# A change to a kernel

A Trainium2 kernel in raw Bass. Each change is traced through the code before it is run; then its result is given, and at the end why.

## The inputs

From the reference program:

~~~python
kernel_name = 'mk_prb_d1_jaxref_r8_417d11'
~~~

The reference program's inputs, by name, type and shape:

~~~text
L0_attn_x: float32 [32, 256, 128]
L0_attn_Wq: float32 [1024, 128]
L0_attn_Wk: float32 [1024, 128]
L0_attn_Wv: float32 [1024, 128]
L0_attn_Wg: float32 [8, 128]
L0_attn_bg: float32 [8]
L0_attn_Wdl: float32 [96, 128]
L0_attn_Lparam: float32 [8, 12]
L0_attn_Wo: float32 [128, 1024]
L0_attn_ln_g: float32 [128]
L0_attn_ln_b: float32 [128]
L0_ffn_rms_w: float32 [128]
L0_ffn_gate_w: float32 [8, 128]
L0_ffn_W1: float32 [8, 128, 512]
L0_ffn_b1: float32 [8, 512]
L0_ffn_W2: float32 [8, 512, 128]
L0_ffn_b2: float32 [8, 128]
~~~

## The kernel

This version passes the check below. Parts that the changes do not touch are left out, as marked.

~~~python
from contextlib import ExitStack
import concourse.bass as bass
import numpy as np
from concourse import mybir
ALU = mybir.AluOpType
ACT = mybir.ActivationFunctionType
F32 = mybir.dt.float32
F32R = mybir.dt.float32r
I32 = mybir.dt.int32
U32 = mybir.dt.uint32
BF16 = mybir.dt.bfloat16
F16 = mybir.dt.float16
AX_X = mybir.AxisListType.X
P = 128
NB, T, D = 32, 256, 128
H = 8
LV = 9
TW = 6
TA = -(-T // TW)
TP = TA * TW
NPL, NPG = 2, 3
NGS = 5
VR = TW * NPL * LV
GR = VR + NPG
KR = GR + TW
GP = 96
ZR = GP + H
E0 = (T - 1) // TW * TW
LW = E0 + P + TW - 1
G_SCALE = 2.0 ** 15
BIG = -30000.0
NT = NB * T // P
E, F = 8, 512
FT = F // P
# ... lines 35 to 41 stand in the diff
           "U0": 0, "U1": 1, "GT": 2, "U2": 0, "U3": 1, "T": 2, "Z0": 0, "Z1": 1, "DL": 2, "Z2": 0, "Z3": 1}
LEFT_BY_ACT = ("U1", "U3")
HALF = NB // 2
XW = D + 4
C_RMS = D
ST = NT + E
# ... lines 48 to 57 stand in the diff
def f16_bits(a):
# ... lines 59 to 75 left out
        "c_eid": bf16_bits(np.tile(np.arange(E, dtype=np.float32), (P, 1))), "c_kP": np.tile(P * np.arange(NT, dtype=np.float32), (P, 1)),
        "c_tile": np.tile(np.arange(ST, dtype=np.float32), (P, 1)),
        "c_ident": np.eye(P, dtype=np.float32),
    }
def build(nc, a, out):
    ctx = ExitStack()
    with ctx:
# ... lines 83 to 86 left out
        def sem(name):
            return ctx.enter_context(nc.semaphore(name))
        level = sb("level", [KR, LW], F16)
        ident = sb("ident", [P, P])
        before = sb("before", [P, P], BF16)
        allones = sb("allones", [P, P], BF16)
        eid = sb("eid", [P, E], BF16)
        kP = sb("kP", [P, NT])
        tileid = sb("tileid", [P, ST])
# ... lines 96 to 100 left out
        wlog = sb("wlog", [P, ZR])
        wlog_p = sb("wlog_p", [P, 2, ZR], F32R)
        zbias = sb("zbias", [ZR, 1])
        lng = sb("lng", [P, D])
        lnb = sb("lnb", [P, D])
        wstage = sb("wstage", [P, 4, H * D])
        w1 = wstage[:].rearrange("p a b -> p (a b)").rearrange("p (e f) -> p e f", e=E)
        w2 = sb("w2", [P, E, FT, D])
        m_p = sb("m_p", [P, 2, H, D], F32R)
        n_p = sb("n_p", [P, 2, H * D], F32R)
        gate = sb("gate", [P, P])
# ... lines 112 to 114 left out
        xn_all = sb("xn_all", [P, NT, XW])
# ... lines 116 to 119 left out
        shift = sb("shift", [P, NT])
# ... lines 121 to 124 left out
        logit = sb("logit", [P, NT * E])
# ... lines 126 to 143 left out
        base = sb("base", [P, 2, 4, D])
# ... lines 145 to 148 left out
        val = sb("val", [KR, H, TP], F16)
# ... lines 150 to 152 left out
        gsum = sb("gsum", [ZR, T])
        lnlam = sb("lnlam", [VC, TP])
        p2 = sb("p2", [VC, TW, NPL, TP], F16)
        pg = sb("pg", [ZR, NPG, T], F16)
        grest = sb("grest", [ZR, T])
# ... lines 158 to 165 left out
        orstd = sb("orstd", [P, 2])
# ... lines 167 to 173 stand in the diff
        hT = aflat[:, 0:2 * F].rearrange("p (k f) -> p k f", k=2)
        xfT = aflat[:, 1024:1024 + 2 * D].rearrange("p (k d) -> p k d", k=2)
        yb = got
        misc = psum("misc", [P, BANKS, 512])
        arg = psum("arg", [P, 2, H, 64])
        sc = psum("sc", [P, 2, 4, P])
        acc = psum("acc", [P, 4, D])
        arg_bank = [arg[:, k].rearrange("p h t -> p (h t)") for k in range(2)]
# ... lines 182 to 221 left out
        def used_before(b, r):
# ... lines 223 to 226 left out
            if b is None:
# ... lines 228 to 233 stand in the diff
            rows = whole[:, p * TP:p * TP + (TW - 1) * step + TP - TW + 1]
            return bass.AP(rows.tensor, rows.offset, [rows.ap[0], [step, TW], [TW, TA]])
        by_q = lnlam[:].rearrange("v (a q) -> v q a", q=TW)
        w_in = sem("w_in")
# ... lines 238 to 240 left out
        wstage_in = sem("wstage_in")
# ... lines 242 to 245 left out
        const_set = sem("const_set")
        gate_scaled = sem("gate_scaled")
        gate_summed = sem("gate_summed")
        gate_ready = sem("gate_ready")
# ... lines 250 to 252 left out
        rstd_done = sem("rstd_done")
        shift_step = sem("shift_step")
        qlog_done = sem("qlog_done")
        rms_done = sem("rms_done")
        logit_out = sem("logit_out")
# ... lines 258 to 262 left out
        score_done = sem("score_done")
# ... lines 264 to 271 stand in the diff
        rank_full = sem("rank_full")
# ... lines 273 to 280 stand in the diff
        xnb_done = sem("xnb_done")
# ... lines 282 to 290 left out
        scan_done = sem("scan_done")
        vhigh_done = sem("vhigh_done")
        part_step = sem("part_step")
        gpart_step = sem("gpart_step")
# ... lines 295 to 297 left out
        exp_done = sem("exp_done")
# ... lines 299 to 316 left out
        xT_done = sem("xT_done")
        h_full = sem("h_full")
        h_done = sem("h_done")
        yx_full = sem("yx_full")
        yx_done = sem("yx_done")
        x_in = [sem(f"x_in{c}") for c in range(4)]
        row_out = [sem(f"row_out{q}") for q in range(SENDS)]
        xs_in = [sem(f"xs_in{q}") for q in range(NS)]
# ... lines 325 to 328 left out
        x_dram = a["x"].rearrange("(n p) d -> p n d", p=P)
        out_dram = out.rearrange("(n p) d -> p n d", p=P)
        rows_dram = nc.dram_tensor("rows_by_slot", (ST * P, XW), F32, kind="Internal").ap()
        v_dram = nc.dram_tensor("values_by_level", (TW, NPL, VC, TP), F16, kind="Internal").ap()
        g_dram = nc.dram_tensor("gates_by_part", (NPG, H, T), F16, kind="Internal").ap()
# ... lines 334 to 364 stand in the diff
            def expert_weights(e):
                sp.dma_start(w1[:, bass.ds(e, 1), :].rearrange("p a f -> p (a f)"), a["w1"][:, bass.ds(F * e, F)]).then_inc(w1_in, 16)
                sp.dma_start(w2[:, bass.ds(e, 1)].rearrange("p a f d -> p (a f d)"), a["w2"][:, bass.ds(F * e, F)]).then_inc(w2_in, 16)
# ... lines 368 to 375 left out
            def store(b, i, k, half):
                if half:
                    sp.wait_ge(res_done, 2 * b - (NB - 2))
                    sp.dma_start(out_dram[:, bass.ds(2 * b, 2), :], base[:, k, 0:2, :]).then_inc(base_out[k], 16)
                    sp.dma_start(out_dram[:, bass.ds(2 * b - NB, 2), :], base[:, k, 2:4, :]).then_inc(base_out[k], 16)
                else:
                    sp.wait_ge(y_step, 3 * b + 3)
# ... lines 383 to 388 stand in the diff
                sp.wait_ge(gpart_step, NGS * c + NGS)
                sp.dma_start(g_dram.rearrange("p h t -> h p t"), pg[GP:ZR]).then_inc(vsent, 16)
                if not (isinstance(c, int) and c == 0):
                    sp.wait_ge(arg_full, 3 * c)
                sp.wait_ge(vsent, 32 * c + 32)
# ... lines 394 to 407 stand in the diff
                load_base(b + 1, 1 - k, loaded_half)
            value_rows(1)
# ... lines 410 to 412 left out
            body(2, 1, 0, False, False)
# ... lines 414 to 420 stand in the diff
            body(12, 6, 0, False, False)
# ... lines 422 to 431 stand in the diff
            def exchange(k, q, last):
                sp.wait_ge(yx_done, k + 1)
                sp.dma_start(y_tiles[:, bass.ds(k, 1), :], yb[:, q:q + 1, :]).then_inc(y_out[q], 16)
                if not last:
                    sp.wait_ge(xf_done, k + (NS + 1))
# ... lines 437 to 455 left out
        def _(pe):
# ... lines 457 to 460 left out
            def mn_products():
                pe.wait_ge(wstage_in, 16)
                for k in range(4):
# ... lines 464 to 470 stand in the diff
            def gate_mean():
# ... lines 472 to 499 stand in the diff
                left = used_before(b, r)
# ... lines 501 to 504 left out
            def r_turn(b, r, c):
                pe.wait_ge(xnb_done, c + 1)
                free_bank(b, r)
                for n in range(2):
                    mm = nc.tensor.transpose(misc[:, bank(b, r), n * P:(n + 1) * P], xnb[:, n], ident[:])
                mm.then_inc(misc_full, 1)
            def r_logits(b, r, k, turn):
                pe.wait_ge(misc_used, nth_left(b, turn) + 1)
                free_bank(b, r)
                three_passes(misc[0:ZR, bank(b, r), 0:T], lambda p: wlog_p[:, p, :], lambda p: xT_p[:, k, p, :]).then_inc(misc_full, 1)
            def r_z(b, k, part):
                for n in part:
                    r = f"Z{n}"
                    free_bank(b, r)
                    for q in range(2):
                        mm = three_passes(misc[:, bank(b, r), q * T:(q + 1) * T], lambda p: m_p[:, p, 2 * n + q, :],
                                          lambda p: xT_p[:, k, p, :])
                    mm.then_inc(misc_full, 1)
# ... lines 523 to 529 left out
            def r_gt(b, c):
                pe.wait_ge(scan_done, c + 1)
                free_bank(b, "GT")
                for n in range(2):
                    mm = nc.tensor.transpose(misc[:, bank(b, "GT"), n * ZR:(n + 1) * ZR], gsum[:, n * P:(n + 1) * P], ident[0:ZR, 0:ZR])
                mm.then_inc(misc_full, 1)
            def arguments(b, k, n, first):
                ks, qt = UNITS[n]
                if n == 0:
# ... lines 539 to 545 stand in the diff
                    for a in range(at // TW, -(-(at + 64) // TW)):
                        t, end = max(at, a * TW), min(at + 64, a * TW + TW)
                        x = E0 - (a * TW - ks * P)
                        mm = nc.tensor.matmul(arg[:, half, :, t - at:end - at], level[:, x:x + P], val[:, :, t:end],
# ... lines 550 to 560 left out
            def weigh(b, n, first, heads=range(H)):
                ks, qt = UNITS[n]
                if 0 in heads:
                    if n == 0 and not first:
                        pe.wait_ge(ln_step, 4 * b - 3)
                    if n == 0 and first:
                        pe.wait_ge(logit_out, 1)
                    pe.wait_ge(mult_done, 6 * b + (2 * n + 2))
                    pe.wait_ge(misc_used, nth_left(b, f"U{2 * ks}") + 1)
                    pe.wait_ge(u_copied, nth_left(b, f"U{2 * ks + 1}") + 1)
                for h in heads:
                    mm = nc.tensor.matmul(acc[:, qt, :], att[:, n, h, :], u[:, ks, h * D:(h + 1) * D],
                                          start=(h == 0 and n < 2), stop=(h == H - 1 and n != 1))
                if H - 1 in heads:
                    mm.then_inc(av_done, 1)
            def body(b, k, first=False, left=NB, seam=False):
                c, kn = b + 1, 1 - k
                rest = not (first or seam)
                one, two = left >= 1, left >= 2
                first_heads, last_heads = range(H // 2), range(H // 2, H)
# ... lines 581 to 583 left out
                scores(b, k, 0, first, (0,))
# ... lines 585 to 601 stand in the diff
                    r_logits(b, "DL", k, "T")
# ... lines 603 to 609 stand in the diff
            def experts():
# ... lines 611 to 624 left out
                def project(k, q):
# ... lines 626 to 628 left out
                    for t in range(FT):
                        pe.wait_ge(h_done, FT * k + (t + 1))
                        mm = nc.tensor.matmul(ybank[q % 2], hT[:, q % 2, t * P:(t + 1) * P],
                                              w2[:, bass.ds(e, 1), t, :].rearrange("p a d -> p (a d)"), start=(t == 0), stop=(t == FT - 1))
                    mm.then_inc(yx_full, 1)
                weigh(HALF - 1, 2, False)
                pe.wait_ge(w2_in, 16 * E)
                pe.wait_ge(tiles_known, 1)
# ... lines 637 to 661 stand in the diff
            body(HALF, 0, seam=True)
            body(HALF + 1, 1)
# ... lines 664 to 670 left out
        def _(act):
# ... lines 672 to 676 left out
            def deviations(n, at, count):
                act.wait_ge(stat_done, n + 1)
                t = bass.ds(at, count)
                nc.scalar.activation(lnv[:, t], dev[:, t], ACT.Ln, bias=consts[:, 0:1], scale=1.0 / D).then_inc(rlog_done, 1)
                act.wait_ge(rlog_done, n + 1)
                nc.scalar.activation(rstd[:, t], lnv[:, t], ACT.Exp, scale=-0.5).then_inc(rstd_done, 1)
            def rms(n, at, count):
                act.wait_ge(shift_step, 3 * n + 3)
                t = bass.ds(at, count)
                nc.scalar.activation(lnq[:, t], msq[:, t], ACT.Ln, bias=consts[:, 3:4], scale=1.0 / D).then_inc(qlog_done, 1)
                act.wait_ge(qlog_done, n + 1)
                nc.scalar.activation(xn_all[:, t, C_RMS], lnq[:, t], ACT.Exp, scale=-0.5).then_inc(rms_done, 1)
            def normal_rows(at, count):
                for j in range(count):
                    t = bass.ds(at + j, 1)
                    row = xn_all[:, t, 0:D].rearrange("p a d -> p (a d)")
# ... lines 693 to 709 stand in the diff
                act.wait_ge(misc_full, nth(b, r) + 1)
                nc.scalar.activation(zz[:], misc[0:ZR, bank(b, r), 0:T], ACT.Identity, bias=zbias[:]).then_inc(zz_done, 1)
# ... lines 712 to 726 left out
            def z_out(b, part):
                for n in part:
                    high(b, f"Z{n}", z_p[:, 0, 2 * n:2 * n + 2, :], misc[:, bank(b, f"Z{n}"), :].rearrange("p (h t) -> p h t", h=2))
# ... lines 730 to 747 left out
            def body(b, k, first=False, left=NB, early=False):
# ... lines 749 to 761 left out
                if one:
# ... lines 763 to 768 stand in the diff
                    z_out(b, (0, 1))
                if two:
# ... lines 771 to 777 stand in the diff
                if isinstance(b, int) and b == HALF - 2:
                    act.wait_ge(score_gap, 1)
                    nc.scalar.activation(logit[:], logit[:], ACT.Exp).then_inc(score_exp, 1)
            def experts():
                def silu(k, q):
# ... lines 783 to 786 left out
                    for t in range(FT):
                        nc.scalar.activation(hT[:, q % 2, t * P:(t + 1) * P], arg_bank[q % 2][:, t * P:(t + 1) * P], ACT.Silu,
                                             bias=b1t[:, bass.ds(e, 1), t]).then_inc(h_done, 1)
                nc.scalar.preload_act_table_set("silu_and_others")
                act.wait_ge(late_in, 32)
# ... lines 792 to 819 stand in the diff
                body(2 * i, 0, early=True)
# ... lines 821 to 830 left out
        def as_f32(ap):
            return ap.bitcast(F32)
        @block.vector
        def _(dve):
# ... lines 835 to 838 left out
            for dst, v in fills:
                nc.vector.memset(dst, v).then_inc(const_set, 1)
            def centre_gate():
                dve.wait_ge(gate_summed, 1)
# ... lines 843 to 849 stand in the diff
                    row = xn_all[:, bass.ds(at + j, 1), 0:D].rearrange("p a d -> p (a d)")
                    nc.vector.bn_stats(lnst[:, j, :], row).then_inc(lnr_step, 1)
                dve.wait_ge(lnr_step, base + count)
                nc.vector.tensor_tensor(diff, lnst[:, 0:count, 1], lnst[:, 0:count, 4], ALU.subtract).then_inc(lnr_step, 1)
                nc.vector.tensor_tensor(total, lnst[:, 0:count, 1:3], lnst[:, 0:count, 4:6], ALU.add).then_inc(lnr_step, 1)
                dve.wait_ge(lnr_step, base + count + 2)
                nc.vector.tensor_tensor(diff, diff, diff, ALU.mult).then_inc(lnr_step, 1)
                nc.vector.tensor_scalar(negmean[:, t], lnsum[:, 0:count, 0], -0.5, None, ALU.mult).then_inc(lnr_step, 1)
                dve.wait_ge(lnr_step, base + count + 4)
                nc.vector.scalar_tensor_tensor(out=dev[:, t], in0=diff, scalar=D / 4.0, in1=lnsum[:, 0:count, 1], op0=ALU.mult,
                                               op1=ALU.add).then_inc(stat_done, 1)
            def split_weights():
                dve.wait_ge(wlog_in, 32)
# ... lines 863 to 879 stand in the diff
            def turn(b, r, k):
                low(b, r, xT_p[:, k, 1, :], misc[:, bank(b, r), 0:T], xT_p[:, k, 0, :])
            def z_out(b, part):
                for n in part:
                    low(b, f"Z{n}", z_p[:, 1, 2 * n:2 * n + 2, :], misc[:, bank(b, f"Z{n}"), :].rearrange("p (h t) -> p h t", h=2),
                        z_p[:, 0, 2 * n:2 * n + 2, :])
# ... lines 886 to 898 left out
            def parts(c, first=False):
                dve.wait_ge(vhigh_done, c + 1)
                if not first:
                    dve.wait_ge(vsent, 32 * c)
                nc.vector.tensor_tensor(owned(1), by_q, owned(0), ALU.subtract).then_inc(part_step, 1)
# ... lines 904 to 949 left out
            def last_sum():
# ... lines 951 to 954 left out
                nc.vector.tensor_tensor(base[:, 1, 0:2, :], base[:, 1, 0:2, :], y[:], ALU.add).then_inc(last_step, 1)
            def twice(t):
                return t[:].rearrange("p (a d) -> p a d", a=1).broadcast_to([P, 2, D])
            def body(b, k, first=False, left=NB, stats=False, sorting=iter(())):
                c, kn = b + 1, 1 - k
# ... lines 960 to 967 stand in the diff
                if one:
# ... lines 969 to 983 left out
                if two:
# ... lines 985 to 990 stand in the diff
                def then(ins):
                    steps[0] += 1
                    ins.then_inc(sort_step, 1)
# ... lines 994 to 998 left out
                def over_t(row, n=NT):
                    return row.rearrange("p (a e) -> p a e", a=1).broadcast_to([P, n, E])
# ... lines 1001 to 1006 stand in the diff
                then(nc.vector.tensor_tensor(te(below[:]), te(logit[:]), over_e(top), ALU.subtract))
                yield
                then(nc.vector.tensor_scalar(lowest[:], below[:], 0.0, float(E), ALU.is_lt, ALU.mult))
                then(nc.vector.tensor_tensor(te(lowest[:]), te(lowest[:]), over_t(eid[:]), ALU.add))
# ... lines 1011 to 1016 stand in the diff
                    ins = nc.vector.tensor_tensor_scan(te(carry[:])[:, 1:NT + 1, e], ones128[:, 0:NT], te(count[:])[:, :, e], 0.0,
                                                       ALU.mult, ALU.add)
                    if e < E - 1:
                        ins.then_inc(sort_step, 1)
# ... lines 1021 to 1048 left out
            def scores_of_experts():
# ... lines 1050 to 1056 stand in the diff
                                        ALU.mult).then_inc(score_gap, 1)
                yield
                dve.wait_ge(score_exp, 1)
                nc.vector.tensor_reduce(top, te(logit[:]), AX_X, ALU.add).then_inc(score_step, 1)
# ... lines 1061 to 1063 left out
            def experts():
# ... lines 1065 to 1077 left out
                def output(k, q):
# ... lines 1079 to 1082 left out
                    nc.vector.tensor_tensor(yb[:, q, :], ybank[q % 2], b2row[:, bass.ds(e, 1), :].rearrange("p a d -> p (a d)"),
                                            ALU.add).then_inc(yx_done, 1)
                dve.wait_ge(w1_in, 16 * E)
                dve.wait_ge(late_in, 32)
# ... lines 1087 to 1104 stand in the diff
            body(2, 0, stats=True, sorting=sorting)
            body(3, 1, stats=True, sorting=sorting)
            with dve.Fori(2, STATS // 2) as i:
                body(2 * i, 0, stats=True)
                body(2 * i + 1, 1, stats=True)
# ... lines 1110 to 1116 stand in the diff
            experts()
# ... lines 1118 to 1127 left out
        def _(pool):
            def pair(t):
                return t[:].rearrange("p (a d) -> p a d", a=1).broadcast_to([P, 2, D])
            def shifts(n, at, count):
                pool.wait_ge(rstd_done, n + 1)
                carry_wait()
                t = bass.ds(at, count)
                nc.gpsimd.tensor_tensor(shift[:, t], negmean[:, t], rstd[:, t], ALU.mult).then_inc(shift_step, 1)
                nc.gpsimd.tensor_tensor(msq[:, t], dev[:, t], rstd[:, t], ALU.mult).then_inc(shift_step, 1)
                pool.wait_ge(shift_step, 3 * n + 2)
                carry_wait()
                nc.gpsimd.tensor_tensor(msq[:, t], msq[:, t], rstd[:, t], ALU.mult).then_inc(shift_step, 1)
                pool.wait_ge(shift_step, 3 * n + 3)
# ... lines 1141 to 1192 left out
            def finish(b, i, k, half):
# ... lines 1194 to 1201 left out
                if half:
# ... lines 1203 to 1208 left out
                    for n in range(2):
                        pool.wait_ge(scored, 2 * b - (NB - n - 1))
                        part = base[:, k, 2 * n:2 * n + 2, :]
                        nc.gpsimd.tensor_tensor(part, part, got[:, 2 * n:2 * n + 2, :], ALU.add).then_inc(res_done, 1)
            def body(b, i, k, half, first=False, more=True):
                if more:
                    pool.wait_ge(misc_full, nth(None if first else b - 1, "T1" if first else "T") + 1)
# ... lines 1216 to 1255 stand in the diff
                body(b, b // 2, b % 2, False)
            pool.wait_ge(score_done, 1)
            for q in range(NS):
                pool.wait_ge(y_out[q], 16 * (ST // NS))
            body(HALF, HALF // 2, 0, False)
            body(HALF + 1, HALF // 2, 1, True)
            with pool.Fori(HALF // 2 + 1, NB // 2 - 1) as i:
                body(2 * i, i, 0, True)
# ... lines 1264 to 1270 stand in the diff
    import concourse.bacc as _bacc
# ... lines 1272 to 1275 left out
    wlog = _np.zeros((D, ZR), _np.float32)
    wlog[:, :VC], wlog[:, GP:] = wdl.T, g["L0_attn_Wg"].T
    zbias = _np.zeros((ZR, 1), _np.float32)
# ... lines 1279 to 1285 stand in the diff
                         by_head(g["L0_attn_Wo"].T)]),
# ... lines 1287 to 1303 left out
~~~

## The check

Each version is built for the chip and then run in the instruction-level simulator with its race detector on. The run must end, and the outputs must be finite and agree with the reference within bounds. A version can fail by a data race, a semaphore race, a deadlock, NaN or inf, wrong values, a read of memory that it has not written, or a refusal by the build. The simulator fills memory that was never written with NaN and refuses most reads of bytes that still belong to an earlier tile.

## Change 1, to the kernel above

~~~diff
--- before.py
+++ after.py
@@ -35,7 +35,7 @@
 LAM_MIN = 2.0 ** -63
 UNITS = [(0, 0), (0, 1), (1, 1)]
 VC = H * LV
-PREPARE = ["T0", "DL0", "Z0", "Z1", "Z2", "Z3", "T1", "GT", "DL1"]
+PREPARE = ["T0", "DL0", "Z0", "Z1", "T1", "Z2", "Z3", "GT", "DL1"]
 BESIDE = ["U0", "U1", "GT", "U2", "U3", "T", "Z0", "Z1", "DL", "Z2", "Z3"]
 BANKS = 3
 BANK_OF = {"T0": 0, "DL0": 1, "T1": 2, "DL1": 1,
@@ -48,10 +48,12 @@
 GRP = 4
 NG = NT // GRP
 CONSTS = 17
-FIRST, STEP = 16, 4
+FIRST, STEP, EARLY = 16, 4, 4
 STATS = (NT - FIRST) // STEP
 READY = 8
-SENDS, SENT0 = 5, 3
+SENDS, SENT0 = 6, 4
+SEND_END = SENT0 - (-NT // SENDS)
+X_TILES = ((0, EARLY), (EARLY, FIRST), (FIRST, 40), (40, NT))
 NS = 4
 def bf16_bits(a):
     return (np.ascontiguousarray(a, np.float32).view(np.uint32) >> 16).astype(np.uint16)
@@ -167,7 +169,8 @@
         y = sb("y", [P, 2, D])
         eflat = expo[:].rearrange("p k h t -> p (k h t)")
         aflat = att[:].rearrange("p k h t -> p (k h t)")
-        stageT = [aflat[:, 512 * k:512 * k + 512] for k in range(2)]
+        turned_x = [t[:, 2048 * k:2048 * k + 2048] for t in (w2[:].rearrange("p e f d -> p (e f d)"), wstage[:].rearrange("p a b -> p (a b)"))
+                    for k in range(2)]
         xs = sb("xs", [P, NS, XW])
         xf = sb("xf", [P, 2, D])
         w1cur = sb("w1cur", [P, 2, F])
@@ -228,6 +231,8 @@
                 return None
             back = None if isinstance(b, int) and b == 0 else b - 1
             return back, next(other for other in reversed(rounds_of(back)) if BANK_OF[other] == BANK_OF[r])
+        def sent(q, end=SEND_END):
+            return len(range(q, min(NT, SENDS * (end - SENT0)), SENDS))
         def owned(p):
             whole = p2[:].rearrange("v q p t -> v (q p t)")
             step = NPL * TP + 1
@@ -264,8 +269,8 @@
         zero_set = sem("zero_set")
         late_in = sem("late_in")
         xn_done = sem("xn_done")
-        turned = sem("turned")
-        unturned = sem("unturned")
+        xT_in = [sem(f"xT_in{c}") for c in range(4)]
+        level_in = sem("level_in")
         logit_full = sem("logit_full")
         sort_step = sem("sort_step")
         onehot_done = sem("onehot_done")
@@ -273,8 +278,7 @@
         sorted_ = sem("sorted_")
         zeroed = sem("zeroed")
         mn_full = sem("mn_full")
-        n_high = sem("n_high")
-        mn_step = sem("mn_step")
+        mn_high = sem("mn_high")
         mn_used = sem("mn_used")
         wlog_step = sem("wlog_step")
         w1_in = sem("w1_in")
@@ -334,31 +338,30 @@
         y_dram = nc.dram_tensor("y_by_slot", (ST * P, D), F32, kind="Internal").ap()
         rows_tiles = rows_dram.rearrange("(n p) d -> p n d", p=P)
         y_tiles = y_dram.rearrange("(n p) d -> p n d", p=P)
-        XC = NT // 4
         block = ctx.enter_context(nc.Block())
-        W_IN = 9 * 16
+        W_IN = 7 * 16
         VROWS = 32
         @block.sync
         def _(sp):
-            def chunk(c):
-                sp.dma_start(xn_all[:, c * XC:(c + 1) * XC, 0:D], x_dram[:, c * XC:(c + 1) * XC, :]).then_inc(x_in[c], 16)
+            def tiles(c):
+                first, end = X_TILES[c]
+                sp.dma_start(xn_all[:, first:end, 0:D], x_dram[:, first:end, :]).then_inc(x_in[c], 16)
+            def columns(c):
+                sp.dma_start(turned_x[c], a["xT"][:, 2048 * c:2048 * c + 2048]).then_inc(xT_in[c], 16)
             def flat(t):
                 names = " ".join("abcd"[:len(t.shape) - 1])
                 return t[:] if len(t.shape) == 2 else t[:].rearrange(f"p {names} -> p ({names})")
+            tiles(0)
             for dst, name in ((ident[:], "c_ident"), (gate[:, 0:E], "gate"), (rmsw[:], "rmsw")):
                 sp.dma_start(dst, a[name]).then_inc(gate_in, 16)
-            chunk(0)
-            sp.dma_start(wstage[:], a["w4"].rearrange("k p d -> p k d")).then_inc(wstage_in, 16)
             for dst, name in ((wlog, "wlog"), (zbias, "zbias")):
                 sp.dma_start(dst[:], a[name]).then_inc(wlog_in, 16)
-            for c in range(1, 4):
-                chunk(c)
-            sp.dma_start(flat(level), a["c_level"].bitcast(F16)).then_inc(w_in, 16)
-            sp.dma_start(val[GR:KR].rearrange("p h t -> p (h t)"), a["c_causal"].bitcast(F16)).then_inc(w_in, 16)
-            for dst, name in ((kP, "c_kP"), (tileid, "c_tile"), (lng, "lng"), (lnb, "lnb")):
-                sp.dma_start(flat(dst), a[name]).then_inc(w_in, 16)
-            for dst, name in ((before, "c_before"), (allones, "c_all"), (eid, "c_eid")):
-                sp.dma_start(flat(dst), a[name].bitcast(BF16)).then_inc(w_in, 16)
+            columns(0)
+            sp.dma_start(wstage[:], a["w4"].rearrange("k p d -> p k d")).then_inc(wstage_in, 16)
+            columns(1)
+            sp.dma_start(flat(level), a["c_level"].bitcast(F16)).then_inc(level_in, 16)
+            sp.dma_start(val[GR:KR].rearrange("p h t -> p (h t)"), a["c_causal"].bitcast(F16)).then_inc(level_in, 16)
+            tiles(1)
             def zero_rows(b):
                 sp.dma_start(rows_tiles[:, b * ST // SENT0:(b + 1) * ST // SENT0, :],
                              rowst[:, 0:1, :].broadcast_to([P, ST // SENT0, XW])).then_inc(zeroed, 16)
@@ -383,6 +386,11 @@
                     for n in range(2):
                         sp.dma_start(out_dram[:, bass.ds(2 * b + n, 1), :], base[:, k, n:n + 1, :]).then_inc(base_out[k], 16)
                 sp.wait_ge(base_out[k], 32 * i + 32)
+            def first_rows():
+                for q in range(SENDS):
+                    sp.wait_ge(row_out[q], 16 * sent(q))
+                for q in range(NS):
+                    sp.dma_start(xs[:, q, :], rows_tiles[:, q, :]).then_inc(xs_in[q], 16)
             def value_rows(c):
                 sp.wait_ge(part_step, c + 1)
                 sp.dma_start(v_dram.rearrange("q p v t -> v (q p) t"), p2[:].rearrange("v q p t -> v (q p) t")).then_inc(vsent, 16)
@@ -394,14 +402,25 @@
                 sp.dma_start(val[0:VR].rearrange("r h t -> r (h t)"),
                              v_dram.rearrange("q p (l h) t -> (q p l) (h t)", h=H)).then_inc(vrows, 16)
                 sp.dma_start(val[VR:GR, :, 0:T], g_dram).then_inc(vrows, 16)
+            sp.wait_ge(const_set, CONSTS)
+            value_rows(0)
+            sp.wait_ge(mn_full, 4)
+            columns(2)
+            columns(3)
+            tiles(2)
+            for dst, name in ((kP, "c_kP"), (tileid, "c_tile"), (lng, "lng"), (lnb, "lnb")):
+                sp.dma_start(flat(dst), a[name]).then_inc(w_in, 16)
+            for dst, name in ((before, "c_before"), (allones, "c_all"), (eid, "c_eid")):
+                sp.dma_start(flat(dst), a[name].bitcast(BF16)).then_inc(w_in, 16)
             load_base(0, 0, False)
             load_base(1, 1, False)
-            sp.wait_ge(const_set, CONSTS)
-            value_rows(0)
+            tiles(3)
             def body(b, i, k, stored_half, loaded_half, weights=False):
                 value_rows(b + 1)
+                if isinstance(b, int) and b == HALF - 1:
+                    first_rows()
                 if weights:
-                    expert_weights(b - (SENT0 + 1))
+                    expert_weights(b - 4)
                 elif isinstance(b, int) and b < SENT0:
                     zero_rows(b)
                 store(b - 1, i - (1 - k), 1 - k, stored_half)
@@ -414,7 +433,7 @@
             body(3, 1, 1, False, False)
             for dst, name in ((b1t, "b1t"), (b2row, "b2row")):
                 sp.dma_start(flat(dst), a[name]).then_inc(late_in, 16)
-            sp.wait_ge(mn_full, 4)
+            sp.wait_ge(logit_full, NG)
             with sp.Fori(2, 6) as i:
                 body(2 * i, i, 0, False, False, weights=True)
                 body(2 * i + 1, i, 1, False, False, weights=True)
@@ -422,10 +441,6 @@
             body(13, 6, 1, False, False)
             body(HALF - 2, HALF // 2 - 1, 0, False, False)
             body(HALF - 1, HALF // 2 - 1, 1, False, True)
-            for q in range(SENDS):
-                sp.wait_ge(row_out[q], 16 * (HALF - SENT0 - (SENDS * (HALF - SENT0) - NT > SENDS - 1 - q)))
-            for q in range(NS):
-                sp.dma_start(xs[:, q, :], rows_tiles[:, q, :]).then_inc(xs_in[q], 16)
             for q in range(NS):
                 sp.wait_ge(xf_done, q + 1)
                 sp.dma_start(xs[:, q, :], rows_tiles[:, NS + q, :]).then_inc(xs_in[q], 16)
@@ -464,7 +479,7 @@
                     src = 2 * (k // 2)
                     for q in range(4):
                         h = 4 * (k % 2) + q
-                        dst = (sc[:, k % 2] if k < 2 else misc[:, k - 1, :].rearrange("p (h d) -> p h d", d=D))[:, q]
+                        dst = (sc[:, k % 2] if k < 2 else arg_bank[k % 2].rearrange("p (h d) -> p h d", d=D))[:, q]
                         mm = nc.tensor.matmul(dst, wstage[:, src, h * D:(h + 1) * D], wstage[:, src + 1, h * D:(h + 1) * D],
                                               start=True, stop=True)
                     mm.then_inc(mn_full, 1)
@@ -472,28 +487,22 @@
                 pe.wait_ge(const_set, CONSTS)
                 pe.wait_ge(gate_scaled, 1)
                 nc.tensor.matmul(misc[:, 0, 0:E], ones128[:], gate[:, 0:E], start=True, stop=True).then_inc(gate_summed, 1)
-            def router(c):
-                groups = range(c * NG // 4, (c + 1) * NG // 4)
-                pe.wait_ge(x_in[c], 16)
+            def router(groups):
+                pe.wait_ge(gate_ready, 1)
                 for j in groups:
+                    c, at = divmod(j * GRP * P, 2048)
+                    if at == 0:
+                        pe.wait_ge(xT_in[c], 16)
                     for n in range(GRP):
-                        mm = nc.tensor.transpose(arg_bank[j % 2][:, n * P:(n + 1) * P], xn_all[:, j * GRP + n, 0:D], ident[:])
-                    mm.then_inc(turned, 1)
-                    if j > groups[0]:
-                        logit_group(j - 1)
-                logit_group(groups[-1])
-            def logit_group(j):
-                pe.wait_ge(unturned, j + 1)
-                pe.wait_ge(gate_ready, 1)
-                for n in range(GRP):
-                    at = (j * GRP + n) * E
-                    wide = min(P, NT * E - at)
-                    mm = nc.tensor.matmul(acc[:].rearrange("p a d -> p (a d)")[:, at:at + wide], stageT[j % 2][:, n * P:(n + 1) * P],
-                                          gate[:, 0:wide], start=True, stop=True, skip_group_check=True)
-                mm.then_inc(logit_full, 1)
+                        to = (j * GRP + n) * E
+                        wide = min(P, NT * E - to)
+                        mm = nc.tensor.matmul(acc[:].rearrange("p a d -> p (a d)")[:, to:to + wide],
+                                              turned_x[c][:, at + n * P:at + n * P + P], gate[:, 0:wide],
+                                              start=True, stop=True, skip_group_check=True)
+                    mm.then_inc(logit_full, 1)
             def ranks():
                 pe.wait_ge(onehot_done, 1)
-                pe.wait_ge(exp_done, 3)
+                pe.wait_ge(exp_done, 6)
                 nc.tensor.matmul(arg_bank[0], before[:], onehot[:], start=True, stop=True)
                 nc.tensor.matmul(arg_bank[1], allones[:], onehot[:], start=True, stop=True).then_inc(rank_full, 1)
             def free_bank(b, r):
@@ -539,7 +548,7 @@
                     pe.wait_ge(vrows, VROWS * b + VROWS)
                 if not (first and n == 0):
                     pe.wait_ge(exp_done, 3 * b + n)
-                if n == 0 and isinstance(b, int) and b == 1:
+                if n == 0 and isinstance(b, int) and b == 2:
                     pe.wait_ge(rank_out, 2)
                 for half in range(2):
                     at = qt * P + 64 * half
@@ -585,17 +594,26 @@
                 r_u(b, k, (0,))
                 scores(b, k, 0, first, (1,))
                 r_u(b, k, (1,))
+                if seam:
+                    pe.wait_ge(yx_done, ST)
                 if one:
                     r_gt(b, c)
+                if first:
+                    router(range(8, 12))
                 arguments(b, k, 1, first)
                 r_u(b, k, (2, 3))
                 scores(b, k, 1, first, (0,))
                 scores(b, k, 1, first, (1,))
                 arguments(b, k, 2, first)
-                weigh(b, 0, first, first_heads)
+                if first:
+                    router(range(12, NG))
+                else:
+                    weigh(b, 0, first, first_heads)
                 scores(b, k, 2, first)
                 if two:
                     r_turn(b, "T", b + 2)
+                if first:
+                    weigh(b, 0, first, first_heads)
                 if one:
                     r_z(b, kn, (0, 1))
                 if two:
@@ -603,7 +621,7 @@
                 weigh(b, 0, first, last_heads)
                 if one:
                     r_z(b, kn, (2, 3))
-                if first:
+                if isinstance(b, int) and b == 1:
                     ranks()
                 weigh(b, 1, first, first_heads)
                 weigh(b, 1, first, last_heads)
@@ -637,25 +655,31 @@
                 pe.wait_ge(misc_used, nth_left(HALF - 1, "Z3") + 1)
                 pe.wait_ge(mult_done, 6 * HALF)
                 staggered(((2, turn_rows), (1, hidden), (0, project)), pe)
-                pe.wait_ge(yx_done, ST)
+                pe.wait_ge(xT_done, ST)
+                pe.wait_ge(h_done, FT * ST)
             pe.wait_ge(gate_in, 48)
             gate_mean()
-            router(0)
+            router(range(0, 2))
+            r_turn(None, "T0", 0)
+            router(range(2, 3))
+            r_logits(None, "DL0", 0, "T0")
+            router(range(3, 4))
             mn_products()
-            r_turn(None, "T0", 0)
+            pe.wait_ge(mn_used, 1)
+            r_z(None, 0, (0, 1))
+            r_turn(None, "T1", 1)
+            router(range(4, 6))
+            pe.wait_ge(mn_used, 2)
+            r_z(None, 0, (2, 3))
+            r_gt(None, 0)
+            router(range(6, 8))
+            r_logits(None, "DL1", 1, "T1")
+            pe.wait_ge(level_in, 32)
             pe.wait_ge(mn_used, 4)
-            r_logits(None, "DL0", 0, "T0")
-            router(1)
-            r_z(None, 0, range(4))
-            r_turn(None, "T1", 1)
-            router(2)
-            r_gt(None, 0)
-            router(3)
-            r_logits(None, "DL1", 1, "T1")
-            pe.wait_ge(w_in, W_IN)
             body(0, 0, first=True)
-            body(1, 1)
-            with pe.Fori(1, HALF // 2) as i:
+            for b in range(1, 4):
+                body(b, b % 2)
+            with pe.Fori(2, HALF // 2) as i:
                 body(2 * i, 0)
                 body(2 * i + 1, 1)
             experts()
@@ -693,17 +717,19 @@
                     nc.scalar.activation(row, row, ACT.Identity, bias=shift[:, t], scale=rstd[:, t]).then_inc(xn_done, 1)
             def rows(b):
                 if not isinstance(b, int) or 1 <= b <= STATS:
-                    deviations(b, FIRST - STEP + STEP * b, STEP)
+                    deviations(b + 1, FIRST - STEP + STEP * b, STEP)
                 if not isinstance(b, int) or 2 <= b <= STATS + 1:
-                    rms(b - 1, FIRST - 2 * STEP + STEP * b, STEP)
+                    rms(b, FIRST - 2 * STEP + STEP * b, STEP)
                 if not isinstance(b, int) or b <= STATS + 1:
                     normal_rows(READY + STEP * b, STEP)
-            def turned_out(c, part=range(NG // 4)):
-                for j in (c * NG // 4 + n for n in part):
-                    act.wait_ge(turned, j + 1)
-                    if j >= 2:
-                        act.wait_ge(logit_full, j - 1)
-                    nc.scalar.copy(stageT[j % 2], arg_bank[j % 2]).then_inc(unturned, 1)
+            def weights_high():
+                for k in range(4):
+                    act.wait_ge(mn_full, k + 1)
+                    if k < 2:
+                        ins = nc.scalar.activation(m_p[:, 0, 4 * k:4 * k + 4, :], sc[:, k], ACT.Copy, scale=float(D) ** -0.5)
+                    else:
+                        ins = nc.scalar.copy(n_p[:, 0, 512 * (k - 2):512 * (k - 1)], arg_bank[k - 2])
+                    ins.then_inc(mn_high, 1)
             def turn(b, r, k):
                 high(b, r, xT_p[:, k, 0, :], misc[:, bank(b, r), 0:T])
             def logits(b, r):
@@ -763,6 +789,9 @@
                     value_high(c)
                 u_out(b, 3)
                 exps(b, k, 2, first)
+                if first:
+                    act.wait_ge(logit_full, NG)
+                    nc.scalar.copy(logit[:], acc[:].rearrange("p a d -> p (a d)")).then_inc(logit_out, 1)
                 if two:
                     turn(b, "T", k)
                 if one:
@@ -771,7 +800,7 @@
                     logits(b, "DL")
                 if one:
                     z_out(b, (2, 3))
-                if first:
+                if isinstance(b, int) and b == 1:
                     act.wait_ge(rank_full, 1)
                     nc.scalar.copy(rank[:], arg_bank[0]).then_inc(rank_out, 1)
                     nc.scalar.copy(count[:], arg_bank[1]).then_inc(rank_out, 1)
@@ -792,28 +821,23 @@
                 act.wait_ge(tiles_known, 1)
                 staggered(((1, silu),), act)
                 nc.scalar.preload_act_table_set("natural_log_exp_and_others")
-            turned_out(0)
-            deviations(0, 0, FIRST)
-            rms(0, 0, FIRST)
-            normal_rows(0, 4)
-            for k in range(2):
-                act.wait_ge(mn_full, 3 + k)
-                nc.scalar.copy(n_p[:, 0, 512 * k:512 * k + 512], misc[:, 1 + k, :]).then_inc(n_high, 1)
+            deviations(0, 0, EARLY)
+            normal_rows(0, EARLY)
             turn(None, "T0", 0)
             act.wait_ge(wlog_in, 32)
             logits(None, "DL0")
-            normal_rows(4, READY - 4)
-            turned_out(1)
-            z_out(None, range(4))
             softlog(None, "DL0", 0)
-            turn(None, "T1", 1)
-            turned_out(2)
             loglam(0)
             value_high(0)
-            turned_out(3)
+            weights_high()
+            z_out(None, (0, 1))
+            turn(None, "T1", 1)
+            z_out(None, (2, 3))
             logits(None, "DL1")
-            act.wait_ge(logit_full, NG)
-            nc.scalar.copy(logit[:], acc[:].rearrange("p a d -> p (a d)")).then_inc(logit_out, 1)
+            deviations(1, EARLY, FIRST - EARLY)
+            rms(0, 0, EARLY)
+            rms(1, EARLY, FIRST - EARLY)
+            normal_rows(EARLY, READY - EARLY)
             body(0, 0, first=True, early=True)
             body(1, 1, early=True)
             with act.Fori(1, STATS // 2) as i:
@@ -843,7 +867,7 @@
                 nc.vector.scalar_tensor_tensor(out=gate[:, 0:E], in0=misc[:, 0, 0:E], scalar=-1.0 / D, in1=gate[:, 0:E], op0=ALU.mult,
                                                op1=ALU.add).then_inc(gate_ready, 1)
             def row_stats(n, at, count):
-                base = 0 if isinstance(n, int) and n == 0 else FIRST + 4 + (STEP + 4) * (n - 1)
+                base = (EARLY + 4) * n if isinstance(n, int) and n < 2 else FIRST + 8 + (STEP + 4) * (n - 2)
                 st, total, diff = lnst[:, 0:count, :], lnsum[:, 0:count, :], lndif[:, 0:count]
                 t = bass.ds(at, count)
                 for j in range(count):
@@ -863,17 +887,27 @@
                 nc.vector.tensor_copy(wlog_p[:, 0, :], wlog[:]).then_inc(wlog_step, 1)
                 dve.wait_ge(wlog_step, 1)
                 nc.vector.tensor_tensor(wlog_p[:, 1, :], wlog[:], as_f32(wlog_p[:, 0, :]), ALU.subtract).then_inc(wlog_step, 1)
-                for k in range(2):
-                    dve.wait_ge(mn_full, 1 + k)
-                    hi, lo = m_p[:, 0, 4 * k:4 * k + 4, :], m_p[:, 1, 4 * k:4 * k + 4, :]
-                    nc.vector.tensor_scalar(hi, sc[:, k], float(D) ** -0.5, None, ALU.mult).then_inc(mn_step, 1)
-                    dve.wait_ge(mn_step, k + 1)
-                    nc.vector.scalar_tensor_tensor(out=lo, in0=sc[:, k], scalar=float(D) ** -0.5, in1=as_f32(hi), op0=ALU.mult,
-                                                   op1=ALU.subtract).then_inc(mn_used, 1)
-                for k in range(2):
-                    dve.wait_ge(n_high, k + 1)
-                    at = slice(512 * k, 512 * k + 512)
-                    nc.vector.tensor_tensor(n_p[:, 1, at], misc[:, 1 + k, :], as_f32(n_p[:, 0, at]), ALU.subtract).then_inc(mn_used, 1)
+            def weights_low():
+                for k in range(4):
+                    dve.wait_ge(mn_high, k + 1)
+                    if k < 2:
+                        ins = nc.vector.scalar_tensor_tensor(out=m_p[:, 1, 4 * k:4 * k + 4, :], in0=sc[:, k], scalar=float(D) ** -0.5,
+                                                             in1=as_f32(m_p[:, 0, 4 * k:4 * k + 4, :]), op0=ALU.mult, op1=ALU.subtract)
+                    else:
+                        at = slice(512 * (k - 2), 512 * (k - 1))
+                        ins = nc.vector.tensor_tensor(n_p[:, 1, at], arg_bank[k - 2], as_f32(n_p[:, 0, at]), ALU.subtract)
+                    ins.then_inc(mn_used, 1)
+            def first_gate_parts():
+                dve.wait_ge(scan_done, 1)
+                g, rest = gsum[GP:ZR, :], grest[GP:ZR, :]
+                nc.vector.tensor_scalar(pg[GP:ZR, 0, :], g, 1.0 / G_SCALE, None, ALU.mult).then_inc(gpart_step, 1)
+                dve.wait_ge(gpart_step, 1)
+                nc.vector.scalar_tensor_tensor(out=rest, in0=pg[GP:ZR, 0, :], scalar=-G_SCALE, in1=g, op0=ALU.mult,
+                                               op1=ALU.add).then_inc(gpart_step, 1)
+                dve.wait_ge(gpart_step, 2)
+                nc.vector.tensor_copy(pg[GP:ZR, 1, :], rest).then_inc(gpart_step, 1)
+                dve.wait_ge(gpart_step, 3)
+                nc.vector.tensor_tensor(pg[GP:ZR, 2, :], rest, pg[GP:ZR, 1, :], ALU.subtract).then_inc(gpart_step, NGS - 3)
             def low(b, r, dst, src, hi):
                 dve.wait_ge(high_done, nth_cut(b, r) + 1)
                 nc.vector.tensor_tensor(dst, src, as_f32(hi), ALU.subtract).then_inc(misc_used, 1)
@@ -960,8 +994,8 @@
                 one, two = left >= 1, left >= 2
                 if one:
                     softplus_scan(c)
-                if stats:
-                    row_stats(b + 1, FIRST + STEP * b, STEP)
+                if stats and not first:
+                    row_stats(b + 2, FIRST + STEP * b, STEP)
                 if not first:
                     statistics(b - 1)
                 u_out(b, 0)
@@ -985,6 +1019,10 @@
                     minus_abs(b + 2)
                 if one:
                     z_out(b, (2, 3))
+                if first:
+                    dve.wait_ge(x_in[2], 16)
+                    row_stats(b + 2, FIRST + STEP * b, STEP)
+                    dve.wait_ge(x_in[3], 16)
                 next(sorting, None)
             def sort():
                 steps = [0]
@@ -1001,6 +1039,8 @@
                 top, expert = small64[:, 0, :], small64[:, 1, :]
                 tiles, ends, starts = small[:, 1], small[:, 2], small[:, 3]
                 total = carry[:, NT * E:(NT + 1) * E]
+                yield
+                yield
                 dve.wait_ge(w_in, W_IN)
                 dve.wait_ge(logit_out, 1)
                 then(nc.vector.tensor_reduce(top, te(logit[:]), AX_X, ALU.max))
@@ -1011,6 +1051,7 @@
                 yield
                 then(nc.vector.tensor_reduce(expert, te(lowest[:]), AX_X, ALU.min))
                 nc.vector.tensor_tensor(te(onehot[:]), over_t(eid[:]), over_e(expert), ALU.is_equal).then_inc(onehot_done, 1)
+                yield
                 yield
                 dve.wait_ge(rank_out, 2)
                 for e in range(E):
@@ -1050,7 +1091,7 @@
                 def te(x):
                     return x.rearrange("p (t e) -> p t e", e=E)
                 top = small64[:, 0, :]
-                dve.wait_ge(rms_done, STATS + 1)
+                dve.wait_ge(rms_done, STATS + 2)
                 nc.vector.tensor_tensor(top, rstd[:], xn_all[:, :, C_RMS], ALU.mult).then_inc(score_step, 1)
                 dve.wait_ge(score_step, 1)
                 nc.vector.tensor_tensor(te(logit[:]), te(below[:]), top.rearrange("p (t a) -> p t a", a=1).broadcast_to([P, NT, E]),
@@ -1087,18 +1128,21 @@
                 staggered(((-1, output), (3, scale_rows), (2, fetch_w1), (2, rows_turned)), dve)
             centre_gate()
             dve.wait_ge(x_in[0], 16)
-            row_stats(0, 0, FIRST)
+            row_stats(0, 0, EARLY)
             split_weights()
             turn(None, "T0", 0)
             minus_abs(0)
-            z_out(None, range(4))
             softplus_scan(0)
+            first_gate_parts()
+            parts(0, True)
+            weights_low()
+            z_out(None, (0, 1))
             turn(None, "T1", 1)
-            parts(0, True)
+            z_out(None, (2, 3))
             gates_out(None, 0)
             minus_abs(1)
-            for c in range(1, 4):
-                dve.wait_ge(x_in[c], 16)
+            dve.wait_ge(x_in[1], 16)
+            row_stats(1, EARLY, FIRST - EARLY)
             sorting, scoring = sort(), scores_of_experts()
             body(0, 0, first=True, stats=True, sorting=sorting)
             body(1, 1, stats=True, sorting=sorting)
@@ -1110,7 +1154,7 @@
             with dve.Fori(STATS // 2, HALF // 2 - 1) as i:
                 body(2 * i, 0)
                 body(2 * i + 1, 1)
-            body(HALF - 2, 0)
+            body(HALF - 2, 0, sorting=sorting)
             next(scoring)
             body(HALF - 1, 1)
             next(scoring)
@@ -1216,40 +1260,39 @@
                     stage_x(b + 2)
                     pool.wait_ge(xnb_done, b + 3)
                 if not half and (not isinstance(b, int) or 1 <= b <= STATS):
-                    shifts(b, FIRST - STEP + STEP * b, STEP)
+                    shifts(b + 1, FIRST - STEP + STEP * b, STEP)
                 elif isinstance(b, int) and b == NB - 2:
                     pool.wait_ge(res_done, NB - 6)
                 if not (isinstance(b, int) and b == NB - 1):
-                    if not half and (not isinstance(b, int) or SENT0 < b < HALF):
+                    if not half and not isinstance(b, int):
                         for q in range(SENDS):
                             pool.wait_ge(row_out[q], 16 * (b - SENT0))
-                    if isinstance(b, int) and b == HALF:
+                    elif isinstance(b, int) and SENT0 < b <= HALF:
                         for q in range(SENDS):
-                            pool.wait_ge(row_out[q], 16 * (HALF - SENT0 - (q == SENDS - 1)))
+                            pool.wait_ge(row_out[q], 16 * sent(q, b))
                     gate_parts(b + 1)
                 if half:
                     fetch_rows(b - 1)
                     if isinstance(b, int) and b == NB - 1:
                         fetch_last()
-                elif not isinstance(b, int) or SENT0 <= b < HALF:
+                elif not isinstance(b, int) or SENT0 <= b < SEND_END:
                     send_rows(b)
                 if not first:
                     finish(b - 1, i - (1 - k), 1 - k, half)
             pool.wait_ge(const_set, CONSTS)
             pool.wait_ge(gate_in, 48)
             nc.gpsimd.tensor_scalar(gate[:, 0:E], gate[:, 0:E], rmsw[:, 0:1], None, ALU.mult).then_inc(gate_scaled, 1)
-            shifts(0, 0, FIRST)
+            shifts(0, 0, EARLY)
             stage_x(0)
             pool.wait_ge(misc_full, nth(None, "T0") + 1)
             stage_x(1)
             pool.wait_ge(xnb_done, 2)
-            gate_parts(0)
+            shifts(1, EARLY, FIRST - EARLY)
             pool.wait_ge(w_in, W_IN)
             body(0, 0, 0, False, first=True)
-            body(1, 0, 1, False)
-            body(2, 1, 0, False)
-            body(3, 1, 1, False)
-            with pool.Fori(2, STATS // 2) as i:
+            for b in range(1, SENT0 + 2):
+                body(b, b // 2, b % 2, False)
+            with pool.Fori(SENT0 // 2 + 1, STATS // 2) as i:
                 body(2 * i, i, 0, False)
                 body(2 * i + 1, i, 1, False)
             for b in range(STATS, HALF):
@@ -1264,7 +1307,7 @@
                 body(2 * i + 1, i, 1, True)
             body(NB - 2, NB // 2 - 1, 0, True, more=False)
             body(NB - 1, NB // 2 - 1, 1, True, more=False)
-NAMES = ["x", "wlog", "zbias", "lng", "lnb", "w4", "c_level", "c_causal", "c_ident",
+NAMES = ["x", "xT", "wlog", "zbias", "lng", "lnb", "w4", "c_level", "c_causal", "c_ident",
          "gate", "rmsw", "b1t", "b2row", "w1", "w2", "c_before", "c_all", "c_eid", "c_kP", "c_tile"]
 def kernel(**inputs):
     import numpy as _np
@@ -1279,7 +1322,7 @@
     zbias[:VC, 0], zbias[GP:, 0] = g["L0_attn_Lparam"][:, :LV].T.reshape(VC), g["L0_attn_bg"]
     by_head = lambda w: w.reshape(H, D, D).transpose(1, 0, 2).reshape(D, H * D)
     data = {
-        "x": g["L0_attn_x"].reshape(NB * T, D),
+        "x": g["L0_attn_x"].reshape(NB * T, D), "xT": g["L0_attn_x"].reshape(NB * T, D).T,
         "wlog": wlog, "zbias": zbias,
         "lng": _np.tile(g["L0_attn_ln_g"][None], (P, 1)), "lnb": _np.tile(g["L0_attn_ln_b"][None], (P, 1)),
         "w4": _np.stack([by_head(g["L0_attn_Wq"]), by_head(g["L0_attn_Wk"]), by_head(g["L0_attn_Wv"]),
~~~

### Trace

1. The hunks, in order.
- Constants: `PREPARE` puts T1 between Z1 and Z2; `EARLY`=4, `SENDS`=6, `SENT0`=4, `SEND_END`, `X_TILES`.
- Buffers: `stageT` (on att) goes; `turned_x` overlays w2 and wstage.
- `sent` counts sends. Semaphores `xT_in`, `level_in`, `mn_high` arrive; `turned`, `unturned`, `n_high`, `mn_step` go.
- SP: new load order, `W_IN`=7*16, `first_rows`, early `value_rows(0)`, wait `logit_full` NG before expert weights.
- PE: n products in `arg_bank`, direct `router`, ranks moved to body 1, new prologue and body order.
- ACT: `deviations`/`rms` numbers shifted by one, `weights_high`, logit copy in body 0, new prologue.
- DVE: `row_stats` base, `weights_low`, `first_gate_parts`, later x waits, sorting yields.
- Pool: `shifts` split, send waits, loops. Host: `xT` added.

2. Does `W_IN` match? kP, tileid, lng and lnb are 4; before, allones and eid are 3; 7*16 = 112. Level and causal give `level_in` 32, and PE waits 32. Both counts agree.

3. `turned_x`: w2 is 8*4*128 = 4096 floats per partition, wstage 4*1024 = 4096, so four pieces of 2048 fit. `columns(2)` and `columns(3)` overwrite wstage only after SP's `wait_ge(mn_full, 4)`, when all w4 reads are complete. The weight loads overwrite both after `wait_ge(logit_full, NG)`, NG = 16. Router groups 0..7 run in the prologue, 8..11 and 12..15 in body 0; group 8 has c = 2, at = 0 and waits `xT_in[2]`. Group 15 is c = 3, at = 1536, covered by group 12's wait. The overwrite order is closed by those two SP waits.

4. The acc bank: the last group writes up to column 512, with `wide` clipped. ACT copies at `wait_ge(logit_full, NG)`, and body 0's `weigh` waits `logit_out` 1, which now follows `router(range(12, NG))` on PE. ACT reaches its copy after `exps(b, k, 2)`, whose arguments PE issued before that router call. No cycle, and no overwrite of logits.

5. The product banks: k = 0,1 write sc[0], sc[1]; k = 2,3 write arg_bank[0], [1]. ACT reads `sc[:, k]` or `arg_bank[k - 2]`, raises `mn_high`, then DVE reads and raises `mn_used`. Z0/Z1 need heads 0..3 (`mn_used` 1), Z2/Z3 heads 4..7 (`mn_used` 2), and body 0 needs all (4). DVE has one PSUM input in each. Ordered and legal.

6. `value_rows(0)` needs part_step 1 and gpart_step 5. `first_gate_parts` gives 1+1+1+2 = 5. DVE reaches it after `softplus_scan(0)`, fed by ACT's `softlog` before `weights_high`; nothing there asks for SP's later loads. Pool's `w_in` wait is met after `mn_full` 4, which PE raises without Pool's body. No startup cycle in the printed lines.

7. Statistics numbering. `row_stats(0)` uses lnr_step 0..8, `row_stats(1)` base 8, count 12, ending at 24 = FIRST + 8, the base for n = 2. DVE n = b+2 for b = 0..11 is 2..13; ACT `deviations(b + 1)` for b = 1..12 is 2..13; Pool `shifts(b + 1)` the same; `rms(b)` for 2..13; final wait `rms_done` 14. Counts agree. x_in[2] and x_in[3] are awaited by DVE in body 0, and ACT's accesses to those rows follow `stat_done`.

8. ACT's prologue: old order was `deviations(0, 0, FIRST)`, `rms(0, 0, FIRST)`, `normal_rows(0, 4)`. New order is `deviations(0, 0, EARLY)`, `normal_rows(0, EARLY)`, with `rms(0, 0, EARLY)` moved to nearly the end. Which wait went with it? `rms` begins `act.wait_ge(shift_step, 3 * n + 3)`.
`normal_rows` is printed whole: loop, `t`, `row`, then `nc.scalar.activation(row, row, ACT.Identity, bias=shift[:, t], scale=rstd[:, t])`. It holds no wait. `shift[:, 0:4]` is written by Pool in `shifts(0, 0, EARLY)`, after `pool.wait_ge(rstd_done, 1)`, raising `shift_step`.

9. Does any other line order ACT behind Pool there? ACT's preceding waits in `deviations` are stat_done 1 and rlog_done 1, both before Pool's write can start: Pool waits on `rstd_done`, raised by the very activation just ahead of `normal_rows`. The next ACT wait is inside `turn`, after `normal_rows`. So ACT reads shift[:, 0:4] with nothing ordering it against Pool's tensor_tensor on another engine. The engines run unsynchronised except for semaphores, per the Trainium skill's architecture page. In time ACT goes straight on while Pool must first see the increment, so stale bytes are likely read too.

10. A second exposure in the same place: `rstd[:, 0:4]` is written by ACT's Exp and read as `scale` by the next ACT instruction, with no `act.wait_ge(rstd_done, 1)`. The Trainium skill's Vector engine page reports a per-partition operand produced just before on the same engine, a ScalarE accumulator used as the next op's `scale`, being read stale without a semaphore. The old order passed through `rms`'s wait on shift_step, which implied rstd_done. Both operands are now unordered.

11. Is the later use safe? `normal_rows(4, 4)` comes after `rms(1, EARLY, 12)`, which waits shift_step 6, covering rows 4..15. In `rows(b)`, `rms(b)` covers 8+4b..11+4b, exactly the rows normalised; b = 0,1 need rows 8..15, already covered. Only the first four rows are exposed.

12. Sends: SEND_END = 4+11 = 15; `sent(q)` is 11 for q = 0..3 and 10 for 4,5, total 64. `first_rows` runs at b = 15, after Pool's last send at b = 14. `send_rows` itself is not printed. PE's ranks wait exp_done 6, so arg banks are drained by body 1's exps; body 2 waits rank_out 2.

13. Weighing: the certain fault is step 9, met in the prologue on every schedule, since no semaphore path exists at all. If shift was never written, the same read also brings in NaN, but the missing order is the root and a race detector should name it first. Deadlock and build refusal found no support. The forecast is a data race on shift (and rstd) at `normal_rows(0, EARLY)`.

Verdict before the run: it fails with a data race (chance of passing: 5 in 100).

### Result

The version read memory that it had not written, or went out of bounds.

~~~text
RuntimeError: Attempt to read data for sbuf tensor shift (id: 36) accessed memory that's uninitialized
~~~

## Trying a fix

Step 9 found this fault: the unwritten `shift` in the message is the bias that `normal_rows(0, EARLY)` reads before Pool's `shifts(0, 0, EARLY)`. Waiting there for `shift_step` 3 restores the moved `rms` wait, and through `rstd_done` also covers step 10's operand.

~~~diff
--- before.py
+++ after.py
@@ -823,4 +823,5 @@
                 nc.scalar.preload_act_table_set("natural_log_exp_and_others")
             deviations(0, 0, EARLY)
+            act.wait_ge(shift_step, 3)
             normal_rows(0, EARLY)
             turn(None, "T0", 0)
~~~

Pool reaches `shift_step` 3 after `rstd_done` 1, which ACT raises before the new wait, so no cycle arises. Increment 4 needs `rstd_done` 2, which ACT raises only afterwards, so the count stays exact. Later `normal_rows` calls already follow a covering `rms`. The remaining risk is a second fault hidden behind this early stop: the moved sorting yields, `send_rows` and the bank order rest partly on lines left out. Chance of passing: 77 in 100.

The patched version passed the check.

The run confirms that the wait cures the fault; the patched version was not run on a chip. It adds a little more order than the first rows need: the first of the three increments belongs to `shift[:, t]`, and the other two to the `msq` products, which `normal_rows` does not read. The earlier first rows and the later `rms` calls stay, and the printed lines show no other such place.

## Why change 1 failed

The deciding rule is in the code and in the Trainium skill's architecture page: engines run their own streams and synchronize only through semaphores. Before the change, the wait at the head of `rms(0, 0, FIRST)` stood between `deviations` and `normal_rows` and protected the bias. A chip could be harmed too, because ACT could take leftover bytes as the bias (not run).

The trace in hindsight. Steps 8 and 9 found the fault. Step 13 chose the wrong kind: "the missing order is the root and a race detector should name it first". That assumed an order of checks which nothing printed supports. The step also left "If shift was never written" open. On the printed lines no write of `shift` is ordered before this read, since call 0 of its printed writer waits for the semaphore that ACT raises just before its read. The stated check refuses a read of unwritten memory, so a read that can come before the first write pointed to that refusal as well. Whether a `fills` entry touches `shift` is not printed, but the message shows that the bytes read had not been written.

Step 10's second exposure, `scale=rstd[:, t]`, was real in the code, but the message names only `shift`. The patched version closes it as well, through Pool's wait on `rstd_done`. The page cited there measured an accumulator output on ScalarE, so its result for an ordinary output is only likely.

To carry over. When a call is moved later, list the waits inside it and the code after its old place that they covered. If a consumer is then no longer ordered behind the first write of a buffer, expect an unwritten read as well as a data race; the missing order alone does not tell which of the two the check reports.
